# A change to a kernel

A Trainium2 kernel in raw Bass. Each change is traced through the code before it is run; then its result is given, and at the end why.

## The inputs

From the reference program:

~~~python
kernel_name = 'mk_decoder_postln_d1_seqx_r4_b80d73'
~~~

The reference program's inputs, by name, type and shape:

~~~text
x: float32 [2, 1024, 256]
ctx_1024: float32 [2, 64, 256]
mask_BxS2_ik0: int32 [2, 64]
L0_attn_qkv_w: float32 [768, 256]
L0_attn_qkv_b: float32 [768]
L0_attn_out_w: float32 [256, 256]
L0_attn_out_b: float32 [256]
L0_xattn_Wq: float32 [256, 256]
L0_xattn_Wk: float32 [256, 256]
L0_xattn_Wv: float32 [256, 256]
L0_xattn_Wo: float32 [256, 256]
L0_ffn_router_w: float32 [256, 16]
L0_ffn_router_b: float32 [16]
L0_ffn_w1: float32 [16, 256, 512]
L0_ffn_b1: float32 [16, 512]
L0_ffn_w2: float32 [16, 512, 256]
L0_ffn_b2: float32 [16, 256]
~~~

## The kernel

This version passes the check below. Parts that the changes do not touch are left out, as marked.

~~~python
from contextlib import ExitStack
import concourse.bass as bass
from concourse import mybir
from concourse.alu_op_type import AluOpType as ALU
F32 = mybir.dt.float32
F32R = mybir.dt.float32r
I32 = mybir.dt.int32
U32 = mybir.dt.uint32
ACT = mybir.ActivationFunctionType
AX = mybir.AxisListType
ds = bass.ds
P = 128
B, S, D = 2, 1024, 256
KD = D // P
NT = B * S // P
TPB = S // P
# ... lines 17 to 20 left out
LG = PAIRS * 2 * VW
E, K, I = 16, 4, 512
# ... lines 23 to 32 stand in the diff
    return t + 1 + BIAS
def freed(t):
    return t + 1
def upto(t, ahead):
    return min(t + ahead, NT - 1) if isinstance(t, int) else t + ahead
def pipeline(eng, n, stages):
    depth = max(skew for skew, _ in stages)
    first = depth + depth % 2 + 2
    pairs = (n - first) // 2
    def static(t):
        for skew, fn in stages:
            if 0 <= t - skew < n:
                fn(t - skew, (t - skew) % 2, (t - skew) // 2)
    for t in range(first):
        static(t)
    if pairs > 0:
        with eng.Fori(first // 2, first // 2 + pairs) as i:
            for q in range(2):
                for skew, fn in stages:
                    par = (q - skew) % 2
                    half = (q - skew - par) // 2
                    fn(i * 2 + (q - skew), par, i + half)
    for t in range(first + 2 * max(pairs, 0), n + depth):
# ... lines 56 to 63 stand in the diff
    w2_rows = w2.rearrange("e h d -> (e h) d")
    with ExitStack() as stack:
        names = []
        def sem(name):
            return stack.enter_context(nc.semaphore(name))
        def count(name):
            s = sem(name)
            names.append(s)
            return s
        def sb(name, shape, dt=F32, where=stack):
            return where.enter_context(nc.sbuf_tensor(name, shape, dt))
        ps = stack.enter_context(nc.psum_tensor("ps", [P, 8, 512], F32))
        ident = sb("ident", [P, P])
        ones = sb("ones", [P, P])
        tri = sb("tri", [P, P])
        iota16i = sb("iota16i", [P, E], I32)
        iota16 = sb("iota16", [P, E])
# ... lines 81 to 89 stand in the diff
        ve = sb("ve", [P, 2])
# ... lines 91 to 97 stand in the diff
        sid_i = sb("sid_i", [1, NSTEP], I32)
        sid = sb("sid", [1, NSTEP])
        early = ExitStack()
        def sbe(name, shape, dt=F32):
# ... lines 102 to 108 stand in the diff
        hide = sbe("hide", [1, B, SK])
        hide_r = sbe("hide_r", [1, B, HPC, SK], F32R)
# ... lines 111 to 120 left out
        kb = sbe("kb", [P, B * KD, HPC, SK])
        vb = sbe("vb", [P, B, PAIRS, 2 * VW])
# ... lines 123 to 129 stand in the diff
        cpT = sbe("cpT", [P, PAIRS, P])
        nmax = sbe("nmax", [P, 2])
# ... lines 132 to 147 left out
        ixf = sbe("ixf", [P, 2, K])
        wsum = sbe("wsum", [P, 2])
        winv = sbe("winv", [P, 2])
        oh = sbe("oh", [P, 2, K, E])
        mk = sbe("mk", [P, 2, E])
        pos = sbe("pos", [P, 2, E])
# ... lines 154 to 160 stand in the diff
        n_qkv = sbs("n_qkv", [P, 3 * KD, D])
        n_out = sbs("n_out", [P, KD, D])
# ... lines 163 to 170 left out
        kt = sbs("kt", [P, KD, P])
        setup.close()
        x1T = sbe("x1T", [P, KD, B * S])
        early.close()
        late = ExitStack()
        def sbl(name, shape, dt=F32):
            return sb(name, shape, dt, late)
        ends = sbl("ends", [P, E])
        ntile = sbl("ntile", [P, E])
        cnt = sbl("cnt", [P, E])
        cmp8 = sbl("cmp8", [P, E, CAP // SLOT])
        cmpe = sbl("cmpe", [P, E, E])
        past = sbl("past", [1, NSTEP, E])
# ... lines 184 to 198 stand in the diff
        b2f = sbl("b2f", [P, 2, D])
        w1_h, w1_l = sbl("w1_h", [P, 2, KD, I], F32R), sbl("w1_l", [P, 2, KD, I], F32R)
        w2_h, w2_l = sbl("w2_h", [P, 2, KI, D], F32R), sbl("w2_l", [P, 2, KI, D], F32R)
        gT_h, gT_l = sbl("gT_h", [P, 2, KD, SLOT], F32R), sbl("gT_l", [P, 2, KD, SLOT], F32R)
# ... lines 203 to 210 stand in the diff
        ld_w = sem("ld_w"); ld_wx = sem("ld_wx"); ld_c = sem("ld_c"); ld_zero = sem("ld_zero")
        ld_x = [sem("ld_x0"), sem("ld_x1")]
        c_pool = sem("c_pool"); c_dve = sem("c_dve"); c_pe = sem("c_pe"); c_act = sem("c_act")
        passed = sem("passed")
        c_mm = sem("c_mm"); z_ok = sem("z_ok")
        xT_ps = count("xT_ps"); sTh = count("sTh"); sTl = count("sTl"); v_ps = count("v_ps")
        vh = count("vh"); vl = count("vl"); xres = count("xres"); xTh = count("xTh"); xTl = count("xTl")
        q_ps = count("q_ps"); qh = count("qh"); ql = count("ql"); s_ps = count("s_ps")
# ... lines 219 to 222 left out
        cq_ps = count("cq_ps"); cqc = count("cqc"); cs_ps = count("cs_ps"); first_ok = sem("first_ok"); causal_ok = sem("causal_ok")
        cmx = count("cmx"); csub = count("csub"); cex = count("cex"); ctp = count("ctp"); cpc = count("cpc"); co_ps = count("co_ps")
        cinv = count("cinv"); co = count("co"); cot = count("cot"); coc = count("coc")
        cy = count("cy"); cres = count("cres"); cbns = count("cbns"); cbna = count("cbna")
# ... lines 227 to 235 stand in the diff
        f_w2 = [sem("f_w20"), sem("f_w21")]; f_b1 = [sem("f_b10"), sem("f_b11")]; f_b2 = [sem("f_b20"), sem("f_b21")]
# ... lines 237 to 245 stand in the diff
        def mm3(pe, o, ah, al, bh, bl, first, last):
            pe.matmul(o, ah, bh, start=first, stop=False)
            pe.matmul(o, ah, bl, start=False, stop=False)
            return pe.matmul(o, al, bh, start=False, stop=last)
# ... lines 250 to 252 left out
        def _(sp):
            for s in names:
                sp.sem_inc(s, BIAS)
            sp.dma_start(n_qkv[:], qkv_w.rearrange("(k p) c -> p k c", p=P)).then_inc(ld_w, 16)
            sp.dma_start(n_out[:], out_w.rearrange("(k p) c -> p k c", p=P)).then_inc(ld_w, 16)
            for n, w in enumerate((wq, wk, wv, wo)):
                sp.dma_start(n_x[:, n], w.rearrange("(k p) c -> p k c", p=P)).then_inc(ld_wx, 16)
            sp.dma_start(n_ctx[:], ctx.rearrange("b s d -> (b s) d")).then_inc(ld_wx, 16)
            def load_x(t, p, k):
                sp.wait_ge(xT_ps, freed(t))
                sp.wait_ge(xres, freed(t))
                sp.dma_start(xs[:, p], x_rows[ds(t * P, P), :]).then_inc(ld_x[p], 16)
            pipeline(sp, NT, [(0, load_x)])
# ... lines 266 to 280 stand in the diff
                sp.dma_start(w1f[:, p], w1_rows[ds(re * D, D), :].rearrange("(k p) h -> p k h", p=P)).then_inc(f_w1[p], 16)
                sp.wait_ge(w2h, freed(t))
                sp.wait_ge(w2l, freed(t))
                sp.dma_start(w2f[:, p], w2_rows[ds(re * I, I), :].rearrange("(p j) d -> p j d", j=KI)).then_inc(f_w2[p], 16)
                sp.wait_ge(gel, freed(t))
                sp.sem_inc(passed, 1)
                sp.dma_start(b1f[:, p], b1[ds(re, 1), :].rearrange("o (p j) -> (o p) j", j=KI)).then_inc(f_b1[p], 16)
            def load_b2(t, p, k):
                r = sp.value_load(tab[0:1, ds(t, 1), 1:2], min_val=0, max_val=E - 1)
# ... lines 290 to 298 stand in the diff
        @block.gpsimd
        def _(pool):
            pool.memset(ident[:], 0.0).then_inc(c_pool, 1)
            pool.memset(ones[:], 1.0).then_inc(c_pool, 1)
            pool.memset(tri[:], 1.0).then_inc(c_pool, 1)
            pool.memset(blk[:], 1.0).then_inc(c_pool, 1)
            pool.memset(mhalf[:], -0.5).then_inc(c_pool, 1)
            pool.memset(trie[:], 1.0).then_inc(c_pool, 1)
# ... lines 307 to 323 stand in the diff
                if isinstance(t, int) and t == 0:
                    pool.wait_ge(c_dve, VO_OK)
                pool.wait_ge(ld_x[p], 16 * k + 16)
                pool.tensor_tensor(x_all[:, ds(t, 1), :], xs[:, ds(p, 1), :], vo[:].unsqueeze(1), ALU.add).then_inc(xres, 1)
            pipeline(pool, NT, [(0, residual)])
            def root(t, p, k):
                pool.wait_ge(var, done(t))
# ... lines 331 to 337 stand in the diff
                    pool.wait_ge(first_ok, t + 1)
                    pool.affine_select(prob[:, p].rearrange("p (h k) -> p h k", k=SK), prob[:, p].rearrange("p (h k) -> p h k", k=SK),
                                       [[0, HEADS], [-1, SK]], ALU.is_ge, HIDDEN, base=0, channel_multiplier=1).then_inc(causal_ok, 1)
            def root2(t, p, k):
                pool.wait_ge(cvar, done(t))
# ... lines 343 to 375 stand in the diff
                for kc in range(KD):
                    for ko in range(KD):
# ... lines 378 to 384 stand in the diff
            for n in range(4):
                turn(1 + n, n_x[:, n])
# ... lines 387 to 436 left out
            pipeline(pe, NT, [(0, turn_x), (1, values)])
            pe.wait_ge(vl, done(NT - 1))
# ... lines 439 to 460 stand in the diff
                pe.wait_ge(ex, done(t))
                pe.wait_ge(ptl, freed(t) + 1)
                for kt in range(TPB):
                    mm = pe.transpose(ps[:, 4 + kt // 4, (kt % 4) * P:(kt % 4 + 1) * P],
                                      prob[:, p, kt * P:(kt + 1) * P], ident[:])
                mm.then_inc(tp, 1)
            def attend(t, p, k):
# ... lines 468 to 476 stand in the diff
                for kc in range(KD):
                    mm = pe.transpose(ps[:, 7, D + kc * P:D + (kc + 1) * P], xs[:, p, kc * P:(kc + 1) * P], ident[:])
                mm.then_inc(t1, 1)
            pipeline(pe, NT, [(2, turn_p), (1, scores), (3, turn_x1), (0, query), (2, attend)])
            pe.wait_ge(x1c, done(NT - 1))
            pe.wait_ge(c_dve, SETUP_DVE)
            def cquery(t, p, k):
# ... lines 484 to 489 left out
            def cscores(t, p, k):
# ... lines 491 to 496 left out
            def cturn_p(t, p, k):
# ... lines 498 to 503 left out
            def cattend(t, p, k):
# ... lines 505 to 511 left out
            def turn_o(t, p, k):
# ... lines 513 to 518 left out
            def project(t, p, k):
# ... lines 520 to 526 left out
            def turn_x2(t, p, k):
# ... lines 528 to 533 left out
            def logits(t, p, k):
# ... lines 535 to 540 left out
            def positions(t, p, k):
                pe.wait_ge(lmk, done(t))
                pe.wait_ge(lcar, freed(t) + 1)
# ... lines 544 to 551 stand in the diff
                pe.wait_ge(gtl, freed(t))
                for c in range(2):
# ... lines 554 to 580 left out
        def _(act):
# ... lines 582 to 591 left out
            act.activation(wqT[:].rearrange("p k c -> p (k c)"), ps[:, 1], ACT.Copy).then_inc(c_act, 1)
            act.wait_ge(c_pe, 5)
            act.activation(woT[:].rearrange("p k c -> p (k c)"), ps[:, 4], ACT.Copy).then_inc(c_act, 1)
            act.wait_ge(c_mm, 1)
            act.activation(a_h[:].rearrange("p k c -> p (k c)"), ps[:, 6], ACT.Copy).then_inc(c_act, 1)
            act.wait_ge(c_mm, 2)
            act.activation(wvo_h[:].rearrange("p k c -> p (k c)"), ps[:, 7], ACT.Copy).then_inc(c_act, 1)
            def x_high(t, p, k):
                act.wait_ge(xT_ps, done(t))
                act.wait_ge(v_ps, freed(t))
                act.activation(sT_h[:, p].rearrange("p k c -> p (k c)"), ps[:, p, 0:D], ACT.Copy).then_inc(sTh, 1)
                act.activation(xT_h[:, :, ds(t * P, P)], ps[:, p, 0:D].rearrange("p (k c) -> p k c", c=P), ACT.Copy).then_inc(xTh, 1)
            def v_high(t, p, k):
                act.wait_ge(v_ps, done(t))
# ... lines 606 to 615 stand in the diff
                act.wait_ge(tp, done(t))
                act.wait_ge(o_ps, freed(t) + 1)
                act.activation(pT_h[:].rearrange("p k c -> p (k c)"), ps[:, 4:6].rearrange("p b c -> p (b c)"),
                               ACT.Copy).then_inc(pth, 1)
            def exps(t, p, k):
                act.wait_ge(mxs, done(t))
                act.wait_ge(s_ps, done(t))
                act.wait_ge(tp, freed(t))
                act.wait_ge(ri, freed(t))
                act.activation(prob[:, p], ps[:, 2 * p:2 * p + 2].rearrange("p b c -> p (b c)"), ACT.Exp,
# ... lines 626 to 632 stand in the diff
                act.wait_ge(cq_ps, done(t))
                act.wait_ge(cs_ps, freed(t))
                act.activation(cq[:, p].rearrange("p k c -> p (k c)"), ps[:, 4, 0:D], ACT.Copy).then_inc(cqc, 1)
            def p_out(t, p, k):
                act.wait_ge(ctp, done(t))
                act.wait_ge(co_ps, freed(t) + 1)
                act.activation(cpT[:].rearrange("p k c -> p (k c)"), ps[:, 2:4].rearrange("p b c -> p (b c)"),
                               ACT.Copy).then_inc(cpc, 1)
            def o_out(t, p, k):
                act.wait_ge(cot, done(t))
                act.wait_ge(cy, freed(t) + 1)
                act.activation(oT[:].rearrange("p k c -> p (k c)"), ps[:, 6, 0:D], ACT.Copy).then_inc(coc, 1)
            def cexps(t, p, k):
                act.wait_ge(csub, done(t))
                act.activation(prob[:, p], prob[:, p], ACT.Exp, scale=0.25).then_inc(cex, 1)
            def x2_turned(t, p, k):
                act.wait_ge(t2, done(t))
                act.wait_ge(lg_ps, freed(t))
                act.activation(x2T[:, p].rearrange("p k c -> p (k c)"), ps[:, 6, D:2 * D], ACT.Copy).then_inc(x2t, 1)
            def keep_x2(t, p, k):
                act.wait_ge(x2, done(t))
                act.activation(x_all[:, ds(p * TPB + k, 1), :], xs[:, ds(p, 1), :], ACT.Copy)
# ... lines 655 to 665 stand in the diff
                act.activation(gT_h[:, p].rearrange("p k c -> p (k c)"), ps[:, p], ACT.Copy).then_inc(gth, 1)
            def gelus(t, p, k):
# ... lines 668 to 671 left out
                for j in range(KI):
                    ins = act.activation(hf[:, p, j], ps[:, 2 + 2 * p + j // 2, (j % 2) * SLOT:(j % 2 + 1) * SLOT],
                                         ACT.Gelu, bias=b1f[:, p, j:j + 1])
                ins.then_inc(gel, 1)
            def h_high(t, p, k):
# ... lines 677 to 686 stand in the diff
            def step(ins):
                n[0] += 1
                ins.then_inc(c_dve, 1)
# ... lines 690 to 702 left out
            for kc in range(KD):
                step(dve.tensor_copy(bvr[:, kc], bv[:, kc:kc + 1].broadcast_to([P, P])))
            dve.wait_ge(c_act, 3)
            low(a_l[:].rearrange(flat), ps[:, 6], a_h[:].rearrange(flat))
# ... lines 707 to 713 stand in the diff
            step(dve.tensor_scalar(hide[:], keep[0:1], -1.0, -HIDDEN, ALU.add, ALU.mult))
            dve.wait_ge(c_dve, n[0])
            for b in range(B):
# ... lines 717 to 750 left out
            def norm(t, p, src, dst, s_in, s_bn, s_ag, s_var, s_rst, s_out):
                dve.wait_ge(s_in, done(t))
                dve.bn_stats(bn[:, p], src).then_inc(s_bn, 1)
                dve.wait_ge(s_bn, done(t))
                dve.sem_inc(passed, 1)
                dve.bn_aggr(mv[:, p], bn[:, p]).then_inc(s_ag, 1)
                dve.wait_ge(s_ag, done(t))
                dve.tensor_scalar(ve[:, p:p + 1], mv[:, p, 1:2], EPS, None, ALU.add).then_inc(s_var, 1)
                dve.wait_ge(s_rst, done(t))
                dve.tensor_scalar(dst, src, mv[:, p, 0:1], rstd[:, p:p + 1], ALU.subtract, ALU.mult).then_inc(s_out, 1)
            dve.wait_ge(xres, done(NT - 1))
            def row_max(t, p, k):
                dve.wait_ge(s_ps, done(t))
                dve.wait_ge(ex, freed(t))
                dve.tensor_reduce(nmax[:, p:p + 1], ps[:, 2 * p:2 * p + 2].rearrange("p b c -> p (b c)"), AX.X, ALU.max).then_inc(mx, 1)
# ... lines 766 to 776 stand in the diff
                dve.wait_ge(o_ps, freed(t) + 1)
                dve.tensor_tensor(pT_l[:].rearrange(flat), ps[:, 4:6].rearrange("p b c -> p (b c)"), f(pT_h[:].rearrange(flat)),
                                  ALU.subtract).then_inc(ptl, 1)
            def finish(t, p, k):
                dve.wait_ge(ex, done(t))
                dve.reciprocal(rinv[:, p:p + 1], rsum[:, p:p + 1]).then_inc(ri, 1)
# ... lines 783 to 789 stand in the diff
            pipeline(dve, NT, [(3, finish), (2, p_low), (1, row_max), (0, q_low)])
# ... lines 791 to 795 left out
            def head_max(t, p, k):
# ... lines 797 to 800 left out
                dve.tensor_reduce(hmax[:, p], scored(t, p), AX.X, ALU.max).then_inc(cmx, 1)
            def sub_max(t, p, k):
# ... lines 803 to 807 left out
            def head_inv(t, p, k):
                dve.wait_ge(co_ps, done(t))
                dve.reciprocal(hinv[:, p].unsqueeze(2), pv[:, :, DK:VW]).then_inc(cinv, 1)
            def head_norm(t, p, k):
# ... lines 812 to 815 left out
            def residual2(t, p, k):
# ... lines 817 to 819 left out
            def stats2(t, p, k):
                dve.wait_ge(cres, done(t))
                dve.bn_stats(bn[:, p], yres[:, p]).then_inc(cbns, 1)
            def aggr2(t, p, k):
# ... lines 824 to 826 left out
            def var2(t, p, k):
# ... lines 828 to 834 left out
            def logits_out(t, p, k):
# ... lines 836 to 838 left out
            def logits_max(t, p, k):
# ... lines 840 to 847 left out
            def largest(t, p, k):
                dve.wait_ge(lpr, done(t))
                dve.sem_inc(passed, 1)
                dve.max(mx8[:, p], rp[:, p]).then_inc(l8, 1)
            def chosen(t, p, k):
                dve.wait_ge(l8, done(t))
                dve.sem_inc(passed, 1)
                dve.max_index(ix8[:, p], mx8[:, p], rp[:, p]).then_inc(li8, 1)
                dve.tensor_reduce(wsum[:, p:p + 1], mx8[:, p, 0:K], AX.X, ALU.add).then_inc(lws, 1)
                dve.wait_ge(li8, done(t))
                dve.tensor_copy(ixf[:, p], ix8[:, p, 0:K]).then_inc(lif, 1)
                dve.wait_ge(lws, done(t))
                dve.reciprocal(winv[:, p:p + 1], wsum[:, p:p + 1]).then_inc(lwi, 1)
# ... lines 861 to 867 stand in the diff
                dve.wait_ge(loh, done(t))
                dve.wait_ge(pos_ps, freed(t))
                dve.tensor_reduce(mk[:, p], oh[:, p].rearrange("p r e -> p e r"), AX.X, ALU.add).then_inc(lmk, 1)
            def rows_of(t, p, k):
# ... lines 872 to 874 left out
                dve.tensor_tensor(pos[:, p], ps[:, 7, D:D + E], carry[:], ALU.add).then_inc(lpos, 1)
            def next_rows(t, p, k):
                dve.wait_ge(pos_ps, done(t))
                dve.tensor_tensor(carry[:], ps[:, 7, D + E:D + 2 * E], carry[:], ALU.add).then_inc(lcar, 1)
            def pick_rows(t, p, k):
                dve.wait_ge(lpos, done(t))
                dve.tensor_tensor(ohp[:, p], oh[:, p], pos[:, p].unsqueeze(1).broadcast_to([P, K, E]), ALU.mult).then_inc(lohp, 1)
            def slots(t, p, k):
                dve.wait_ge(lohp, done(t))
                dve.tensor_reduce(slotf[:, p], ohp[:, p], AX.X, ALU.add).then_inc(lsl, 1)
            def indices(t, p, k):
                dve.wait_ge(lsl, done(t))
                for r in range(K):
# ... lines 888 to 896 stand in the diff
                m[0] += 1
                ins.then_inc(tb_pool, 1)
                dve.wait_ge(tb_pool, m[0])
            NB = CAP // SLOT
            dve.wait_ge(lcar, done(NT - 1))
# ... lines 902 to 907 left out
            tstep(dve.tensor_tensor(past[:], sid[:].unsqueeze(2).broadcast_to([1, NSTEP, E]),
                                    ends[0:1].unsqueeze(1).broadcast_to([1, NSTEP, E]), ALU.is_ge))
# ... lines 910 to 933 stand in the diff
                dve.tensor_copy(w1_h[:, p], w1f[:, p]).then_inc(w1h, 1)
                dve.wait_ge(w1h, done(t))
                dve.tensor_tensor(w1_l[:, p], w1f[:, p], f(w1_h[:, p]), ALU.subtract).then_inc(w1l, 1)
            def w2_high(t, p, k):
# ... lines 938 to 943 stand in the diff
                dve.tensor_tensor(gT_l[:, p].rearrange(flat), ps[:, p], f(gT_h[:, p].rearrange(flat)), ALU.subtract).then_inc(gtl, 1)
            def h_low(t, p, k):
                dve.wait_ge(hh, done(t))
                dve.wait_ge(yps, freed(t))
                dve.tensor_tensor(h_l[:, p], hf[:, p], f(h_h[:, p]), ALU.subtract).then_inc(hl, 1)
            def y_out(t, p, k):
# ... lines 950 to 977 stand in the diff
def kernel(**inputs):
# ... lines 979 to 991 left out
~~~

## The check

Each version is built for the chip and then run in the instruction-level simulator with its race detector on. The run must end, and the outputs must be finite and agree with the reference within bounds. A version can fail by a data race, a semaphore race, a deadlock, NaN or inf, wrong values, a read of memory that it has not written, or a refusal by the build. The simulator fills memory that was never written with NaN and refuses most reads of bytes that still belong to an earlier tile.

## Change 1, to the kernel above

~~~diff
--- before.py
+++ after.py
@@ -23,10 +23,13 @@
 KI = I // P
 CAP = B * S
 SLOT = 256
+RW = D + 16
+NOWHERE = B * S * K
 NSTEP = (B * S * K) // SLOT + E - 1
 EPS = 1e-5
 NEG = -10000.0
 HIDDEN = NEG * 4.0
+POOL_SETUP = 21
 VO_OK, SETUP_DVE = 18, 29
 BIAS = 2
 def done(t):
@@ -56,8 +59,8 @@
         static(t)
 def decoder_layer(nc, x, ctx, mask, qkv_w, qkv_b, out_w, out_b, wq, wk, wv, wo,
                   router_w, router_b, w1, b1, w2, b2, out):
-    xg_dram = nc.dram_tensor("expert_rows", [E * CAP, D], F32, kind="Internal").ap()
-    yg_dram = nc.dram_tensor("expert_out", [NSTEP * SLOT, D], F32, kind="Internal").ap()
+    xg_dram = nc.dram_tensor("expert_rows", [E * CAP + SLOT, RW], F32, kind="Internal").ap()
+    yg_dram = nc.dram_tensor("expert_out", [NOWHERE, D], F32, kind="Internal").ap()
     x_rows = x.rearrange("b s d -> (b s) d")
     out_rows = out.rearrange("b s d -> (b s) d")
     w1_rows = w1.rearrange("e d h -> (e d) h")
@@ -81,9 +84,6 @@
         mhalf = sb("mhalf", [P, 1])
         carry = sb("carry", [P, E])
         x_all = sb("x_all", [P, NT, D])
-        slot_all = sb("slot_all", [P, NT, K])
-        exp_all = sb("exp_all", [P, NT, K])
-        yrow_all = sb("yrow_all", [P, NT, K], U32)
         wts_all = sb("wts_all", [P, NT, K])
         bn = sb("bn", [P, 2, 6])
         mv = sb("mv", [P, 2, 2])
@@ -91,7 +91,7 @@
         rstd = sb("rstd", [P, 2])
         yres = sb("yres", [P, 2, D])
         xs = sb("xs", [P, 2, D])
-        tab = sb("tab", [1, NSTEP, 4], I32)
+        tab = sb("tab", [1, NSTEP, 2], I32)
         thr_i = sb("thr_i", [P, CAP // SLOT], I32)
         thr = sb("thr", [P, CAP // SLOT])
         trie = sb("trie", [P, E, E])
@@ -102,7 +102,8 @@
             return sb(name, shape, dt, early)
         a_h, a_l = sbe("a_h", [P, KD, D], F32R), sbe("a_l", [P, KD, D], F32R)
         wvo_h, wvo_l = sbe("wvo_h", [P, KD, D], F32R), sbe("wvo_l", [P, KD, D], F32R)
-        zeros = sbe("zeros", [P, 1, D])
+        zeros = sbe("zeros", [P, 1, RW])
+        home_i = sbe("home_i", [P, 2, K], I32)
         blk = sbe("blk", [P, HPC])
         mask_i = sbe("mask_i", [P, B, SK], I32)
         keep = sbe("keep", [P, B, SK])
@@ -123,7 +124,7 @@
         xT_h, xT_l = sbe("xT_h", [P, KD, B * S], F32R), sbe("xT_l", [P, KD, B * S], F32R)
         v_h, v_l = sbe("v_h", [P, NT, D], F32R), sbe("v_l", [P, NT, D], F32R)
         sT_h, sT_l = sbe("sT_h", [P, 2, KD, P], F32R), sbe("sT_l", [P, 2, KD, P], F32R)
-        q_h, q_l = sbe("q_h", [P, 2, KD, P], F32R), sbe("q_l", [P, 2, KD, P], F32R)
+        q_h, q_l = sbe("q_h", [P, KD, 2, P], F32R), sbe("q_l", [P, KD, 2, P], F32R)
         prob = sbe("prob", [P, 2, S])
         pT_h, pT_l = sbe("pT_h", [P, TPB, P], F32R), sbe("pT_l", [P, TPB, P], F32R)
         cq = sbe("cq", [P, 2, KD, P])
@@ -154,7 +155,7 @@
         ohp = sbe("ohp", [P, 2, K, E])
         slotf = sbe("slotf", [P, 2, K])
         idx = sbe("idx", [P, 2, K], U32)
-        xd = sbe("xd", [P, 2, D])
+        xd = sbe("xd", [P, 2, K, RW])
         setup = ExitStack()
         def sbs(name, shape, dt=F32):
             return sb(name, shape, dt, setup)
@@ -184,15 +185,12 @@
         past2 = sbl("past2", [1, NSTEP, E])
         es = sbl("es", [1, NSTEP])
         st = sbl("st", [1, NSTEP])
-        live = sbl("live", [1, NSTEP])
         row = sbl("row", [1, NSTEP])
-        delta = sbl("delta", [P, E])
-        first_row = sbl("first_row", [P, E])
-        owner = sbl("owner", [P, NT * K, E])
-        shift = sbl("shift", [P, NT * K, E])
-        moved = sbl("moved", [P, NT * K])
-        tabf = sbl("tabf", [1, NSTEP, 4])
-        xg = sbl("xg", [P, 2, 2, D])
+        tabf = sbl("tabf", [1, NSTEP, 2])
+        xg = sbl("xg", [P, 2, 2, RW])
+        home = sbl("home", [P, 2, 2])
+        home_on = sbl("home_on", [P, 2, 2])
+        home_row = sbl("home_row", [P, 2, 2], U32)
         w1f = sbl("w1f", [P, 2, KD, I])
         w2f = sbl("w2f", [P, 2, KI, D])
         b1f = sbl("b1f", [P, 2, KI])
@@ -203,8 +201,7 @@
         hf = sbl("hf", [P, 2, KI, SLOT])
         h_h, h_l = sbl("h_h", [P, 2, KI, SLOT], F32R), sbl("h_l", [P, 2, KI, SLOT], F32R)
         yb = sbl("yb", [P, 2, 2, D])
-        gat = sbl("gat", [P, 2, K, D])
-        gidx = sbl("gidx", [P, 2, K], U32)
+        gat = sbl("gat", [P, NT, K, D])
         acc = sbl("acc", [P, 2, K, D])
         ot = sbl("ot", [P, 2, D])
         late.close()
@@ -227,9 +224,9 @@
         cvar = count("cvar"); crst = count("crst"); x2 = count("x2")
         t2 = count("t2"); x2t = count("x2t"); lg_ps = count("lg_ps"); lgb = count("lgb"); lmx = count("lmx")
         lex = count("lex"); lin = count("lin"); lpr = count("lpr"); l8 = count("l8"); li8 = count("li8")
-        lif = count("lif"); lxa = count("lxa"); loh = count("loh"); lmk = count("lmk"); lws = count("lws"); lwi = count("lwi")
+        lif = count("lif"); loh = count("loh"); lmk = count("lmk"); lws = count("lws"); lwi = count("lwi")
         lw = count("lw"); pos_ps = count("pos_ps"); lpos = count("lpos"); lcar = count("lcar"); lohp = count("lohp"); lsl = count("lsl")
-        lidx = count("lidx"); xdc = count("xdc"); lall = count("lall")
+        lidx = count("lidx"); xdc = count("xdc"); dest = count("dest")
         sc_dma = [[sem(f"sc_dma{p}{r}") for r in range(K)] for p in range(2)]
         tb = sem("tb"); tb_pool = sem("tb_pool")
         f_x = [sem("f_x0"), sem("f_x1")]; f_w1 = [sem("f_w10"), sem("f_w11")]
@@ -237,9 +234,9 @@
         w1h = count("w1h"); w1l = count("w1l"); w2h = count("w2h"); w2l = count("w2l")
         gt = count("gt"); gth = count("gth"); gtl = count("gtl"); hps = count("hps"); gel = count("gel")
         hh = count("hh"); hl = count("hl"); yps = count("yps"); yok = count("yok")
-        st_y = [sem("st_y0"), sem("st_y1")]
-        gix = count("gix")
-        g_dma = [[sem(f"g_dma{p}{r}") for r in range(K)] for p in range(2)]
+        st_y = [[sem(f"st_y{p}{c}") for c in range(2)] for p in range(2)]
+        hm = count("hm"); hmon = count("hmon"); hmrow = count("hmrow")
+        g_dma = [sem("g_dma0"), sem("g_dma1")]
         ac = [count(f"ac{r}") for r in range(K)]
         ebns = count("ebns"); ebna = count("ebna"); evar = count("evar"); erst = count("erst"); eo = count("eo")
         st_o = [sem("st_o0"), sem("st_o1")]
@@ -266,15 +263,18 @@
             sp.wait_ge(z_ok, 1)
             with sp.Fori(0, E * CAP // (8 * P)) as i:
                 sp.dma_start(xg_dram[ds(i * (8 * P), 8 * P), :].rearrange("(p c) d -> p c d", c=8),
-                             zeros[:].broadcast_to([P, 8, D])).then_inc(ld_zero, 16)
+                             zeros[:].broadcast_to([P, 8, RW])).then_inc(ld_zero, 16)
+            sp.dma_start(xg_dram[E * CAP:E * CAP + SLOT, :].rearrange("(p c) d -> p c d", p=P),
+                         zeros[:].broadcast_to([P, SLOT // P, RW])).then_inc(ld_zero, 16)
             sp.wait_ge(tb, 1)
             for p in range(2):
                 for r in range(K):
                     sp.wait_ge(sc_dma[p][r], 16 * (NT // 2))
             def load_step(t, p, k):
-                rx = sp.value_load(tab[0:1, ds(t, 1), 0:1], min_val=0, max_val=E * CAP - SLOT)
+                rx = sp.value_load(tab[0:1, ds(t, 1), 0:1], min_val=0, max_val=E * CAP)
                 re = sp.value_load(tab[0:1, ds(t, 1), 1:2], min_val=0, max_val=E - 1)
                 sp.wait_ge(gt, freed(t))
+                sp.wait_ge(hm, freed(t))
                 sp.dma_start(xg[:, p], xg_dram[ds(rx, SLOT), :].rearrange("(c p) d -> p c d", p=P)).then_inc(f_x[p], 16)
                 sp.wait_ge(w1h, freed(t))
                 sp.wait_ge(w1l, freed(t))
@@ -290,9 +290,16 @@
                 sp.wait_ge(yok, freed(t))
                 sp.dma_start(b2f[:, p], b2[ds(r, 1), :].broadcast_to([P, D])).then_inc(f_b2[p], 16)
             pipeline(sp, NSTEP, [(0, load_step), (2, load_b2)])
+            for p in range(2):
+                for c in range(2):
+                    sp.wait_ge(st_y[p][c], 16 * ((NSTEP + 1 - p) // 2))
+            def load_results(t, p, k):
+                sp.dma_start(gat[:, ds(t, 1)].rearrange("p a r d -> p (a r d)"),
+                             yg_dram[ds(t * P * K, P * K), :].rearrange("(p r) d -> p (r d)", r=K)).then_inc(g_dma[p], 16)
             def store_out(t, p, k):
                 sp.wait_ge(eo, done(t))
                 sp.dma_start(out_rows[ds(t * P, P), :], ot[:, p]).then_inc(st_o[p], 16)
+            pipeline(sp, NT, [(0, load_results)])
             pipeline(sp, NT, [(0, store_out)])
             for p in range(2):
                 sp.wait_ge(st_o[p], 16 * (NT // 2))
@@ -307,17 +314,20 @@
             pool.iota(iota16i[:], [[1, E]], base=0, channel_multiplier=0).then_inc(c_pool, 1)
             pool.iota(thr_i[:], [[SLOT, CAP // SLOT]], base=0, channel_multiplier=0).then_inc(c_pool, 1)
             pool.iota(sid_i[:], [[1, NSTEP]], base=0, channel_multiplier=0).then_inc(c_pool, 1)
-            pool.wait_ge(c_pool, 9)
+            pool.memset(xd[:], 0.0).then_inc(c_pool, 1)
+            pool.iota(home_i[:], [[-TPB * P * K, 2], [-1, K]], base=NOWHERE + P * K, channel_multiplier=-K).then_inc(c_pool, 1)
+            pool.wait_ge(c_pool, 11)
             pool.affine_select(ident[:], ident[:], [[-1, P]], ALU.not_equal, 1.0, base=0, channel_multiplier=1).then_inc(c_pool, 1)
             pool.affine_select(tri[:], tri[:], [[1, P]], ALU.is_gt, 0.0, base=0, channel_multiplier=-1).then_inc(c_pool, 1)
             pool.affine_select(blk[:], blk[:], [[-DK, HPC]], ALU.is_ge, 0.0, base=0, channel_multiplier=1).then_inc(c_pool, 1)
             pool.affine_select(trie[:], trie[:], [[1, E], [-1, E]], ALU.is_ge, 0.0, base=0, channel_multiplier=0).then_inc(c_pool, 1)
-            pool.wait_ge(c_pool, 13)
+            pool.wait_ge(c_pool, 15)
             pool.affine_select(blk[:], blk[:], [[DK, HPC]], ALU.is_ge, 0.0, base=DK - 1, channel_multiplier=-1).then_inc(c_pool, 1)
             pool.tensor_copy(iota16[:], iota16i[:]).then_inc(c_pool, 1)
             pool.tensor_copy(thr[:], thr_i[:]).then_inc(c_pool, 1)
             pool.tensor_copy(sid[:], sid_i[:]).then_inc(c_pool, 1)
-            pool.wait_ge(c_pool, 17)
+            pool.tensor_copy(xd[:, :, :, D], home_i[:]).then_inc(c_pool, 1)
+            pool.wait_ge(c_pool, 20)
             pool.tensor_scalar(carry[:], iota16[:], float(CAP), 0.0, ALU.mult, ALU.add).then_inc(c_pool, 1)
             pool.memset(zeros[:], 0.0).then_inc(z_ok, 1)
             def residual(t, p, k):
@@ -331,7 +341,7 @@
                 pool.tensor_tensor(rstd[:, p:p + 1], ve[:, p:p + 1], mhalf[:], ALU.pow).then_inc(rst, 1)
             def keep_x1(t, p, k):
                 pool.wait_ge(x1, done(t))
-                pool.tensor_copy(x_all[:, ds(p * TPB + k, 1), :], xs[:, ds(p, 1), :]).then_inc(x1k, 1)
+                pool.tensor_copy(x_all[:, ds(t, 1), :], xs[:, ds(p, 1), :]).then_inc(x1k, 1)
             pipeline(pool, NT, [(0, root), (0, keep_x1)])
             def causal(t, p, k):
                 if isinstance(t, int) and t < B:
@@ -343,33 +353,32 @@
                 pool.tensor_tensor(rstd[:, p:p + 1], ve[:, p:p + 1], mhalf[:], ALU.pow).then_inc(crst, 1)
             def dispatch(t, p, k):
                 pool.wait_ge(lidx, done(t))
+                pool.wait_ge(dest, done(t))
                 pool.wait_ge(xdc, done(t))
                 pool.sem_inc(passed, 1)
                 for r in range(K):
                     pool.indirect_dma_start(
                         out=xg_dram, out_offset=bass.IndirectOffsetOnAxis(ap=idx[:, p, r:r + 1], axis=0),
-                        in_=xd[:, p], in_offset=None).then_inc(sc_dma[p][r], 16)
-            pool.wait_ge(ld_zero, 16 * (E * CAP // (8 * P)))
+                        in_=xd[:, p, r], in_offset=None).then_inc(sc_dma[p][r], 16)
+            pool.wait_ge(ld_zero, 16 * (E * CAP // (8 * P) + 1))
             pipeline(pool, NT, [(1, causal), (3, root2), (5, dispatch)])
             def split_w2(t, p, k):
                 pool.wait_ge(w2h, done(t))
                 pool.wait_ge(yps, freed(t))
                 pool.tensor_tensor(w2_l[:, p], w2f[:, p], f(w2_h[:, p]), ALU.subtract).then_inc(w2l, 1)
-            pipeline(pool, NSTEP, [(0, split_w2)])
-            for p in range(2):
-                pool.wait_ge(st_y[p], 16 * ((NSTEP + 1 - p) // 2))
-            def gather(t, p, k):
-                pool.wait_ge(gix, done(t))
-                pool.wait_ge(ac[K - 1], freed(t))
+            def results(t, p, k):
+                pool.wait_ge(yok, done(t))
+                pool.wait_ge(hmrow, done(t))
                 pool.sem_inc(passed, 1)
-                for r in range(K):
+                for c in range(2):
                     pool.indirect_dma_start(
-                        out=gat[:, p, r], out_offset=None, in_=yg_dram,
-                        in_offset=bass.IndirectOffsetOnAxis(ap=gidx[:, p, r:r + 1], axis=0)).then_inc(g_dma[p][r], 16)
+                        out=yg_dram, out_offset=bass.IndirectOffsetOnAxis(ap=home_row[:, p, c:c + 1], axis=0),
+                        in_=yb[:, p, c], in_offset=None, bounds_check=NOWHERE - 1, oob_is_err=False).then_inc(st_y[p][c], 16)
+            pipeline(pool, NSTEP, [(0, split_w2), (3, results)])
             def root3(t, p, k):
                 pool.wait_ge(evar, done(t))
                 pool.tensor_tensor(rstd[:, p:p + 1], ve[:, p:p + 1], mhalf[:], ALU.pow).then_inc(erst, 1)
-            pipeline(pool, NT, [(0, gather), (1, root3)])
+            pipeline(pool, NT, [(0, root3)])
         @block.tensor
         def _(pe):
             def turn(bank, w):
@@ -378,7 +387,7 @@
                         mm = pe.transpose(ps[:, bank, kc * D + ko * P:kc * D + (ko + 1) * P],
                                           w[:, ko, kc * P:(kc + 1) * P], ident[:])
                 mm.then_inc(c_pe, 1)
-            pe.wait_ge(c_pool, 18)
+            pe.wait_ge(c_pool, POOL_SETUP)
             pe.wait_ge(ld_w, 32)
             turn(0, n_out)
             pe.wait_ge(ld_wx, 80)
@@ -439,22 +448,24 @@
             pe.wait_ge(vh, done(NT - 1))
             pe.wait_ge(xTl, done(NT - 1))
             def query(t, p, k):
-                pe.wait_ge(ql, freed(t) + 1)
+                if p:
+                    return
+                pe.wait_ge(ql, freed(k) + 1)
                 for jc in range(KD):
                     for ic in range(KD):
-                        mm = mm3(pe, ps[:, 6, jc * P:(jc + 1) * P],
+                        mm = mm3(pe, ps[:, 6, jc * 2 * P:(jc + 1) * 2 * P],
                                  a_h[:, ic, jc * P:(jc + 1) * P], a_l[:, ic, jc * P:(jc + 1) * P],
-                                 xT_h[:, ic, ds(p * S + k * P, P)], xT_l[:, ic, ds(p * S + k * P, P)], ic == 0, ic == KD - 1)
+                                 xT_h[:, ic, ds(t * P, 2 * P)], xT_l[:, ic, ds(t * P, 2 * P)], ic == 0, ic == KD - 1)
                 mm.then_inc(q_ps, 1)
             def scores(t, p, k):
-                pe.wait_ge(ql, done(t))
-                pe.wait_ge(qh, done(t))
+                pe.wait_ge(ql, done(k))
+                pe.wait_ge(qh, done(k))
                 pe.wait_ge(ex, freed(t))
+                b = t // TPB
                 for jc in range(KD):
                     for kh in range(2):
-                        mm = mm3(pe, ps[:, 2 * p + kh, :], q_h[:, p, jc], q_l[:, p, jc],
-                                 xT_h[:, jc, p * S + kh * 512:p * S + (kh + 1) * 512],
-                                 xT_l[:, jc, p * S + kh * 512:p * S + (kh + 1) * 512],
+                        mm = mm3(pe, ps[:, 2 * p + kh, :], q_h[:, jc, p], q_l[:, jc, p],
+                                 xT_h[:, jc, ds(b * S + kh * 512, 512)], xT_l[:, jc, ds(b * S + kh * 512, 512)],
                                  jc == 0, jc == KD - 1)
                 mm.then_inc(s_ps, 1)
             def turn_p(t, p, k):
@@ -468,9 +479,11 @@
                 pe.wait_ge(ptl, done(t))
                 pe.wait_ge(pth, done(t))
                 pe.wait_ge(x1c, freed(t) + 1)
+                b = t // TPB
                 for kt in range(TPB):
-                    mm = mm3(pe, ps[:, 7, 0:D], pT_h[:, kt], pT_l[:, kt], v_h[:, p * TPB + kt], v_l[:, p * TPB + kt],
-                             kt == 0, kt == TPB - 1)
+                    mm = mm3(pe, ps[:, 7, 0:D], pT_h[:, kt], pT_l[:, kt],
+                             v_h[:, ds(b * TPB + kt, 1), :].rearrange("p a d -> p (a d)"),
+                             v_l[:, ds(b * TPB + kt, 1), :].rearrange("p a d -> p (a d)"), kt == 0, kt == TPB - 1)
                 mm.then_inc(o_ps, 1)
             def turn_x1(t, p, k):
                 pe.wait_ge(x1, done(t))
@@ -544,8 +557,8 @@
                 pe.wait_ge(cres, done(upto(t, 1)))
                 pe.matmul(ps[:, 7, D:D + E], tri[:], mk[:, p], start=True, stop=True)
                 pe.matmul(ps[:, 7, D + E:D + 2 * E], ones[:], mk[:, p], start=True, stop=True).then_inc(pos_ps, 1)
-            pipeline(pe, NT, [(2, cturn_p), (3, turn_o), (1, cscores), (4, turn_x2), (5, positions), (3, project),
-                              (4, logits), (2, cattend), (0, cquery)])
+            pipeline(pe, NT, [(1, cscores), (2, cturn_p), (3, turn_o), (4, turn_x2), (5, positions), (3, project),
+                              (0, cquery), (4, logits), (2, cattend)])
             pe.wait_ge(lcar, done(NT - 1))
             def turn_g(t, p, k):
                 pe.wait_ge(f_x[p], 16 * k + 16)
@@ -606,10 +619,12 @@
                 act.activation(v_h[:, ds(t, 1), :].rearrange("p a d -> p (a d)"), ps[:, 2 + p, 0:D], ACT.Copy).then_inc(vh, 1)
             pipeline(act, NT, [(0, x_high), (1, v_high)])
             def q_high(t, p, k):
-                act.wait_ge(q_ps, done(t))
-                act.wait_ge(s_ps, freed(t))
+                if p:
+                    return
+                act.wait_ge(q_ps, done(k))
+                act.wait_ge(s_ps, freed(t) + 1)
                 for jc in range(KD):
-                    ins = act.activation(q_h[:, p, jc], ps[:, 6, jc * P:(jc + 1) * P], ACT.Identity,
+                    ins = act.activation(q_h[:, jc].rearrange("p a c -> p (a c)"), ps[:, 6, jc * 2 * P:(jc + 1) * 2 * P], ACT.Identity,
                                          bias=u[:, jc:jc + 1])
                 ins.then_inc(qh, 1)
             def p_high(t, p, k):
@@ -626,7 +641,7 @@
                                bias=nmaxs[:, p:p + 1], scale=1.0 / 16.0, accum_out=rsum[:, p:p + 1]).then_inc(ex, 1)
             def x1_turned(t, p, k):
                 act.wait_ge(t1, done(t))
-                act.activation(x1T[:, :, ds(p * S + k * P, P)], ps[:, 7, D:2 * D].rearrange("p (k c) -> p k c", c=P),
+                act.activation(x1T[:, :, ds(t * P, P)], ps[:, 7, D:2 * D].rearrange("p (k c) -> p k c", c=P),
                                ACT.Copy).then_inc(x1c, 1)
             pipeline(act, NT, [(2, p_high), (3, x1_turned), (0, q_high), (1, exps)])
             def q_out(t, p, k):
@@ -655,11 +670,11 @@
                 if not (isinstance(t, int) and t < 2):
                     for r in range(K):
                         act.wait_ge(sc_dma[p][r], 16 * k)
-                act.activation(xd[:, p], xs[:, p], ACT.Copy).then_inc(xdc, 1)
+                act.activation(xd[:, p, :, 0:D], xs[:, p].unsqueeze(1).broadcast_to([P, K, D]), ACT.Copy).then_inc(xdc, 1)
             def rexps(t, p, k):
                 act.wait_ge(lmx, done(t))
                 act.activation(lexp[:, p], lg[:, p], ACT.Exp, bias=lmax[:, p:p + 1], accum_out=lsum[:, p:p + 1]).then_inc(lex, 1)
-            pipeline(act, NT, [(3, o_out), (2, p_out), (4, x2_turned), (4, keep_x2), (0, q_out), (1, cexps), (4, rexps)])
+            pipeline(act, NT, [(3, o_out), (4, x2_turned), (2, p_out), (1, cexps), (0, q_out), (4, rexps), (4, keep_x2)])
             def g_high(t, p, k):
                 act.wait_ge(gt, done(t))
                 act.wait_ge(hps, freed(t))
@@ -677,10 +692,7 @@
                 act.wait_ge(gel, done(t))
                 act.wait_ge(yps, freed(t))
                 act.activation(h_h[:, p], hf[:, p], ACT.Copy).then_inc(hh, 1)
-            def store_step(t, p, k):
-                act.wait_ge(yok, done(t))
-                act.dma_start(yg_dram[ds(t * SLOT, SLOT), :].rearrange("(c p) d -> p c d", p=P), yb[:, p]).then_inc(st_y[p], 16)
-            pipeline(act, NSTEP, [(4, store_step), (1, gelus), (0, g_high), (1, h_high)])
+            pipeline(act, NSTEP, [(1, gelus), (0, g_high), (1, h_high)])
         @block.vector
         def _(dve):
             n = [0]
@@ -707,7 +719,7 @@
             dve.wait_ge(c_act, 4)
             low(wvo_l[:].rearrange(flat), ps[:, 7], wvo_h[:].rearrange(flat))
             step(dve.tensor_scalar(keep[:], mask_i[:], 0.0, None, ALU.not_equal))
-            dve.wait_ge(c_pool, 18)
+            dve.wait_ge(c_pool, POOL_SETUP)
             step(dve.tensor_copy(one_r[:], ones[0:1]))
             step(dve.memset(vb[:], 0.0))
             dve.wait_ge(c_dve, n[0])
@@ -766,11 +778,13 @@
                 dve.wait_ge(mx, done(t))
                 dve.tensor_scalar(nmaxs[:, p:p + 1], nmax[:, p:p + 1], -1.0 / 16.0, None, ALU.mult).then_inc(mxs, 1)
             def q_low(t, p, k):
-                dve.wait_ge(qh, done(t))
-                dve.wait_ge(s_ps, freed(t))
+                if p:
+                    return
+                dve.wait_ge(qh, done(k))
+                dve.wait_ge(s_ps, freed(t) + 1)
                 for jc in range(KD):
-                    ins = dve.scalar_tensor_tensor(q_l[:, p, jc], ps[:, 6, jc * P:(jc + 1) * P], u[:, jc:jc + 1],
-                                                   f(q_h[:, p, jc]), ALU.add, ALU.subtract)
+                    ins = dve.scalar_tensor_tensor(q_l[:, jc].rearrange("p a c -> p (a c)"), ps[:, 6, jc * 2 * P:(jc + 1) * 2 * P], u[:, jc:jc + 1],
+                                                   f(q_h[:, jc].rearrange("p a c -> p (a c)")), ALU.add, ALU.subtract)
                 ins.then_inc(ql, 1)
             def p_low(t, p, k):
                 dve.wait_ge(pth, done(t))
@@ -783,7 +797,7 @@
                 dve.wait_ge(ri, done(t))
                 dve.wait_ge(o_ps, done(t))
                 dve.scalar_tensor_tensor(yres[:, p], ps[:, 7, 0:D], rinv[:, p:p + 1],
-                                         x_all[:, ds(p * TPB + k, 1), :].rearrange("p a d -> p (a d)"), ALU.mult, ALU.add).then_inc(res, 1)
+                                         x_all[:, ds(t, 1), :].rearrange("p a d -> p (a d)"), ALU.mult, ALU.add).then_inc(res, 1)
                 dve.wait_ge(t1, freed(t))
                 dve.wait_ge(x1k, freed(t))
                 norm(t, p, yres[:, p], xs[:, p], res, bns, bna, var, rst, x1)
@@ -861,7 +875,6 @@
                 dve.wait_ge(lif, done(t))
                 dve.tensor_tensor(oh[:, p], iota16[:].unsqueeze(1).broadcast_to([P, K, E]),
                                   ixf[:, p].unsqueeze(2).broadcast_to([P, K, E]), ALU.is_equal).then_inc(loh, 1)
-                dve.tensor_copy(exp_all[:, ds(p * TPB + k, 1), :].rearrange("p a r -> p (a r)"), ixf[:, p]).then_inc(lxa, 1)
                 dve.wait_ge(lwi, done(t))
                 dve.tensor_scalar(wts_all[:, ds(p * TPB + k, 1), :].rearrange("p a r -> p (a r)"), mx8[:, p, 0:K], winv[:, p:p + 1],
                                   None, ALU.mult).then_inc(lw, 1)
@@ -888,9 +901,9 @@
                     if not (isinstance(t, int) and t < 2):
                         dve.wait_ge(sc_dma[p][r], 16 * k)
                 dve.tensor_copy(idx[:, p], slotf[:, p]).then_inc(lidx, 1)
-                dve.tensor_copy(slot_all[:, ds(p * TPB + k, 1), :].rearrange("p a r -> p (a r)"), slotf[:, p]).then_inc(lall, 1)
-            pipeline(dve, NT, [(1, head_max), (1, sub_max), (2, head_inv), (3, residual2), (2, head_norm), (4, logits_out),
-                               (3, stats2), (4, logits_max), (5, rows_of), (3, aggr2), (5, next_rows), (3, var2), (5, pick_rows),
+                dve.tensor_scalar(xd[:, p, :, D], xd[:, p, :, D], -float(P * K), None, ALU.add).then_inc(dest, 1)
+            pipeline(dve, NT, [(1, head_max), (1, sub_max), (3, residual2), (3, stats2), (2, head_inv), (2, head_norm), (4, logits_out),
+                               (4, logits_max), (5, rows_of), (3, aggr2), (5, next_rows), (3, var2), (5, pick_rows),
                                (4, router_inv), (5, slots), (4, router_probs), (3, norm2), (5, indices), (4, largest), (4, chosen)])
             m = [0]
             def tstep(ins):
@@ -910,24 +923,12 @@
             tstep(dve.tensor_reduce(es[:], past[:], AX.X, ALU.add))
             tstep(dve.tensor_tensor(past2[:], past[:], ntile[0:1].unsqueeze(1).broadcast_to([1, NSTEP, E]), ALU.mult))
             tstep(dve.tensor_reduce(st[:], past2[:], AX.X, ALU.add))
-            tstep(dve.tensor_scalar(live[:], es[:], float(E), None, ALU.is_lt))
             tstep(dve.tensor_tensor(row[:], sid[:], st[:], ALU.subtract))
             tstep(dve.tensor_scalar(row[:], row[:], float(SLOT), None, ALU.mult))
             tstep(dve.scalar_tensor_tensor(row[:], es[:], float(CAP), row[:], ALU.mult, ALU.add))
-            tstep(dve.tensor_tensor(tabf[:, :, 0], row[:], live[:], ALU.mult))
+            tstep(dve.tensor_scalar(tabf[:, :, 0], row[:], float(E * CAP), None, ALU.min))
             tstep(dve.tensor_scalar(tabf[:, :, 1], es[:], float(E - 1), None, ALU.min))
-            tstep(dve.tensor_scalar(tabf[:, :, 2], tabf[:, :, 1], float(D), None, ALU.mult))
-            tstep(dve.tensor_scalar(tabf[:, :, 3], tabf[:, :, 1], float(I), None, ALU.mult))
             dve.tensor_copy(tab[:], tabf[:]).then_inc(tb, 1)
-            tstep(dve.tensor_tensor(first_row[:], ends[:], ntile[:], ALU.subtract))
-            tstep(dve.tensor_scalar(first_row[:], first_row[:], float(SLOT), None, ALU.mult))
-            tstep(dve.scalar_tensor_tensor(delta[:], iota16[:], -float(CAP), first_row[:], ALU.mult, ALU.add))
-            dve.wait_ge(lall, done(NT - 1))
-            tstep(dve.tensor_tensor(owner[:], iota16[:].unsqueeze(1).broadcast_to([P, NT * K, E]),
-                                    exp_all[:].rearrange("p t r -> p (t r)").unsqueeze(2).broadcast_to([P, NT * K, E]), ALU.is_equal))
-            tstep(dve.tensor_tensor(shift[:], owner[:], delta[:].unsqueeze(1).broadcast_to([P, NT * K, E]), ALU.mult))
-            tstep(dve.tensor_reduce(moved[:], shift[:], AX.X, ALU.add))
-            tstep(dve.tensor_tensor(yrow_all[:].rearrange("p t r -> p (t r)"), moved[:], slot_all[:].rearrange("p t r -> p (t r)"), ALU.add))
             def split_w1(t, p, k):
                 dve.wait_ge(f_w1[p], 16 * k + 16)
                 dve.wait_ge(hps, freed(t))
@@ -938,6 +939,14 @@
                 dve.wait_ge(f_w2[p], 16 * k + 16)
                 dve.wait_ge(yps, freed(t))
                 dve.tensor_copy(w2_h[:, p], w2f[:, p]).then_inc(w2h, 1)
+            def home_in(t, p, k):
+                dve.wait_ge(f_x[p], 16 * k + 16)
+                dve.wait_ge(hmon, freed(t))
+                dve.tensor_copy(home[:, p], xg[:, p, :, D]).then_inc(hm, 1)
+            def home_further(t, p, k):
+                dve.wait_ge(hm, done(t))
+                dve.wait_ge(hmrow, freed(t))
+                dve.tensor_copy(home_on[:, p], home[:, p]).then_inc(hmon, 1)
             def g_low(t, p, k):
                 dve.wait_ge(gth, done(t))
                 dve.wait_ge(hps, freed(t))
@@ -950,28 +959,42 @@
                 dve.wait_ge(yps, done(t))
                 dve.wait_ge(f_b2[p], 16 * k + 16)
                 if not (isinstance(t, int) and t < 2):
-                    dve.wait_ge(st_y[p], 16 * k)
+                    for c in range(2):
+                        dve.wait_ge(st_y[p][c], 16 * k)
+                dve.wait_ge(hmon, done(t))
+                dve.tensor_scalar(home_row[:, p], home_on[:, p], -1.0, float(NOWHERE), ALU.mult, ALU.add).then_inc(hmrow, 1)
                 dve.tensor_tensor(yb[:, p], ps[:, 6 + p].rearrange("p (c d) -> p c d", d=D),
                                   b2f[:, p].unsqueeze(1).broadcast_to([P, 2, D]), ALU.add).then_inc(yok, 1)
-            pipeline(dve, NSTEP, [(3, y_out), (1, w2_high), (0, split_w1), (0, g_low), (1, h_low)])
-            def stage_idx(t, p, k):
-                if not (isinstance(t, int) and t < 2):
-                    for r in range(K):
-                        dve.wait_ge(g_dma[p][r], 16 * k)
-                dve.tensor_copy(gidx[:, p], yrow_all[:, ds(t, 1), :].rearrange("p a r -> p (a r)")).then_inc(gix, 1)
-            def combine(t, p, k):
-                prev = x_all[:, ds(t, 1), :].rearrange("p a d -> p (a d)")
-                for r in range(K):
-                    dve.wait_ge(g_dma[p][r], 16 * k + 16)
+            pipeline(dve, NSTEP, [(3, y_out), (2, home_further), (0, home_in), (1, w2_high), (0, split_w1), (0, g_low), (1, h_low)])
+            def term(r):
+                def add(t, p, k):
                     if r:
+                        prev = acc[:, p, r - 1]
                         dve.wait_ge(ac[r - 1], done(t))
-                    dve.scalar_tensor_tensor(acc[:, p, r], gat[:, p, r], wts_all[:, ds(t, 1), r:r + 1].rearrange("p a r -> p (a r)"),
+                    else:
+                        prev = x_all[:, ds(t, 1), :].rearrange("p a d -> p (a d)")
+                        dve.wait_ge(g_dma[p], 16 * k + 16)
+                    dve.scalar_tensor_tensor(acc[:, p, r], gat[:, ds(t, 1), r].rearrange("p a d -> p (a d)"),
+                                             wts_all[:, ds(t, 1), r:r + 1].rearrange("p a r -> p (a r)"),
                                              prev, ALU.mult, ALU.add).then_inc(ac[r], 1)
-                    prev = acc[:, p, r]
+                return add
+            def stats3(t, p, k):
+                dve.wait_ge(ac[K - 1], done(t))
+                dve.bn_stats(bn[:, p], acc[:, p, K - 1]).then_inc(ebns, 1)
+            def aggr3(t, p, k):
+                dve.wait_ge(ebns, done(t))
+                dve.sem_inc(passed, 1)
+                dve.bn_aggr(mv[:, p], bn[:, p]).then_inc(ebna, 1)
+            def var3(t, p, k):
+                dve.wait_ge(ebna, done(t))
+                dve.tensor_scalar(ve[:, p:p + 1], mv[:, p, 1:2], EPS, None, ALU.add).then_inc(evar, 1)
+            def norm3(t, p, k):
+                dve.wait_ge(erst, done(t))
                 if not (isinstance(t, int) and t < 2):
                     dve.wait_ge(st_o[p], 16 * k)
-                norm(t, p, acc[:, p, K - 1], ot[:, p], ac[K - 1], ebns, ebna, evar, erst, eo)
-            pipeline(dve, NT, [(0, stage_idx), (1, combine)])
+                dve.tensor_scalar(ot[:, p], acc[:, p, K - 1], mv[:, p, 0:1], rstd[:, p:p + 1], ALU.subtract, ALU.mult).then_inc(eo, 1)
+            assert K == 4
+            pipeline(dve, NT, [(1, stats3), (0, term(0)), (1, aggr3), (0, term(1)), (1, var3), (0, term(2)), (0, term(3)), (1, norm3)])
 _INS = ['x', 'ctx_1024', 'mask_BxS2_ik0', 'L0_attn_qkv_w', 'L0_attn_qkv_b', 'L0_attn_out_w', 'L0_attn_out_b',
         'L0_xattn_Wq', 'L0_xattn_Wk', 'L0_xattn_Wv', 'L0_xattn_Wo', 'L0_ffn_router_w', 'L0_ffn_router_b',
         'L0_ffn_w1', 'L0_ffn_b1', 'L0_ffn_w2', 'L0_ffn_b2']
~~~

### Trace

1. Hunks in order.
- Constants: RW=272, NOWHERE=8192, POOL_SETUP=21.
- DRAM: `xg_dram` gains SLOT rows and a wider row. `yg_dram` becomes [8192, 256].
- SBUF: `slot_all`, `exp_all`, `yrow_all`, `gidx` and the shift tables go. `home*`, `home_i`, RW-wide `zeros`, `xd`, `xg`, and `gat` [P,16,4,256] come in. `q_h`/`q_l` are re-laid in tile pairs.
- Semaphores: `dest`, `hm`, `hmon`, `hmrow` are new; `st_y` is per (p,c); `g_dma` is one per parity.
- SP: an extra zero DMA, `hm` wait, `load_results`.
- Pool: two more setup ops and a `home_i` copy, a wider dispatch, a `results` scatter in place of the gather.
- PE/ACT/DVE: paired query, batch index `t // TPB`, stage reorders, `home_in`/`home_further`, split final stages.

2. Pool setup count. Six memsets and three iotas make 9; `xd` and `home_i` make 11; four selects 15; the select and four copies 20; `carry` 21. `POOL_SETUP = 21` matches, and `pool.wait_ge(c_pool, 11)` orders the `xd` memset before the copy into column D.

3. Home numbers. `home_i` holds 8192+512-4096p-r-4·partition. `dest` subtracts 512 before each dispatch. At k=0, p=0 the value is 8192-r-4·partition; at k=7, p=1 it is 8192-(15·512+4·partition+r). `home_row` = 8192-value gives tile·512+4·partition+r, from 0 to 8191, in the `(p r)` order that `load_results` reads. An empty row holds 0, gives 8192, and falls to `bounds_check=NOWHERE - 1, oob_is_err=False`. All 8192 rows get one writer each.

4. Can the `xd` column D update race dispatch? `indices` waits `sc_dma[p][r]` at 16·k from t=2, before the `tensor_scalar`; dispatch waits `dest`. ACT writes only `0:D`, behind the same waits. Closed by those lines.

5. Dead steps. es=16 makes row ≥ 32768, clipped to 32768. Rows 32768..33023 are zeroed by the added DMA, and Pool waits 16·(32+1) before any scatter. In bounds and written.

6. Paired query. For t=0, k=0: `ql >= 2` holds through BIAS. q_high at t=2 waits `s_ps >= 4`, which is done(1), so both tiles of pair 0 are consumed before `q_h` is rewritten. Query k=1 waits ql≥3=done(0), so bank 6 is drained. Scores(t=3) wait done(1), produced at t=2. Each jc group fills 256 columns and closes before the next one starts, so the bit clearing in bank 6 does no harm. In iteration T even, PE scores(T-1) precede query(T), and q_high(T) needs only these two: no cycle.

7. Tile indices. `finish`, `keep_x1` and `x1T` all move to t together, matching `residual`'s x_all[t]. The cross phase keeps p*TPB+k. PE waits `x1c` done(15) before it. The residual2 lines are left out.

8. Cross-phase order. residual2(T-3) needs project(T-3); PE reaches it after cscores(T-1), cturn_p(T-2), turn_o(T-3), turn_x2(T-4) and positions(T-5). Their inputs come from iteration T-1 or from ACT's leading `o_out`. head_inv(T-2) needs cattend(T-2), last on PE, fed by `p_out`. No cycle is visible. Bank waits of logits and cquery are left out, so nothing is claimed there.

9. Expert loop. DVE order is y_out(T-3), home_further(T-2), home_in(T). home_in(T) waits hmon done(T-2), set just before it. SP reloads `xg` behind `hm` freed, so column D is read first. y_out(T-2) waits scatter T-4, which Pool issues after split_w2(T-1); that needs w2h(T-1), made in DVE iteration T. Earlier, so no loop. `yb` and `home_row` are rewritten only after both `st_y[p][c]` reach 16·k, so at most one scatter is in flight per semaphore. Totals: 24 for p=0 and 23 for p=1 out of 47, as the SP loop demands.

10. Space. Late tiles: w1f 8, w2f 8, b2f 2, split weights 32, gT 8, hf 8, h 16, yb 4, xg 4.25, gat 64, acc 8, ot 2 and tables about 8.5 make about 173 KiB. Persistent tiles add about 24. About 197 is more than 5 KiB below the 208 KiB that the Trainium skill gives as usable.

11. Results loading. `load_results` has no wait in its body: `sp.dma_start(gat[:, ds(t, 1)]..., ...).then_inc(g_dma[p], 16)`, over 16 tiles. The loads for t=0, 2, 4, ..., 14 all increment g_dma[0]; the odd ones g_dma[1]. The reader is `dve.wait_ge(g_dma[p], 16 * k + 16)`: 16 at t=0, 32 at t=2, 64 at t=6, 128 at t=14. Can the wait for 16 be met without load 0?

12. Search for a closing line. Distinct `gat` slices remove the need for a buffer wait, and with it any wait holding load 2 until load 0 is consumed. The only SP waits ahead are on `st_y`, before the whole loop. So loads 0 and 2 are in flight together on one semaphore. The Trainium skill's DMA page says that up to 16 engines post completion parts independently, that two DMAs in flight sharing a semaphore let a wait of 16·(k+1) pass before DMA k lands, and that one issuing queue does not order completions. Thus 16 on g_dma[0] can include parts of load 2. Only the last wait, 128, equals a full total.

13. Contrast with the other streams. `ld_x` loads wait for `xT_ps` and `xres` freed; `f_x` waits for `gt` and `hm`; `f_w1`, `f_w2`, `f_b1`, `f_b2` wait for their consumers; `st_o` is waited before `ot` is rewritten. `ld_zero` and `ld_wx` put many DMAs in flight, but their printed waits ask for the whole total. `g_dma` is the only stream with several in flight and partial waits. The suspicion stands.

14. Last stages. term(0..3) chain through `ac`; stats3, aggr3, var3, norm3 trail one tile with their own waits. `mv[p]` is rewritten two tiles later, behind stats3's wait on `ac[K - 1]`, which is incremented by a term(3) that DVE issues after norm3. No further fault is seen.

15. Weighing. Routing arithmetic, pairing and expert ordering hold. The one exposed fault is in steps 11 and 12: partial waits on g_dma that increments of different loads can meet, present on every schedule since nothing orders the loads. The consequence on `gat` would be a stale read, but the ambiguous wait itself comes first. The forecast is a semaphore race; the remaining doubt is whether the detector treats loads of one queue as ordered.

Verdict before the run: it fails with a semaphore race (chance of passing: 20 in 100).

### Result

The version failed with a semaphore race.

~~~text
SemaphoreRace: DVE (I-5215) waits for semaphore $229 g_dma0 >= 16, which can be met by SP (I-722) (incremented it to 16) and also by SP (I-745) (incremented it to 48): on hardware the wait may pass after either.
~~~

## Trying a fix

Steps 11 and 12 found this: DVE's wait for `g_dma0 >= 16` is `term(0)`'s at t=0. SP's I-722 (to 16) and I-745 (to 48) are ungated `load_results` loads. Waiting for the parity's total, 128, leaves no uncounted increment and keeps every load ungated, without adding semaphores.

~~~diff
--- before.py
+++ after.py
@@ -974,5 +974,5 @@
                     else:
                         prev = x_all[:, ds(t, 1), :].rearrange("p a d -> p (a d)")
-                        dve.wait_ge(g_dma[p], 16 * k + 16)
+                        dve.wait_ge(g_dma[p], 16 * (NT // 2))
                     dve.scalar_tensor_tensor(acc[:, p, r], gat[:, ds(t, 1), r].rearrange("p a d -> p (a d)"),
                                              wts_all[:, ds(t, 1), r:r + 1].rearrange("p a r -> p (a r)"),
~~~

Each parity has eight loads, so 128 needs all of them and nothing increments the semaphore afterwards. No new deadlock appears: the loads wait only on `st_y` totals, and `store_out` follows them on SP without any load needing a DVE result. No space or semaphore is added. The cost is that `term(0)` starts only once its parity has landed. The remaining risk is a second fault in the final stages or wrong values that the first message hid. Chance of passing: 82 in 100.

The patched version passed the check.

The pass confirms that waiting for the whole total ends the ambiguity: each parity's count of 128 needs all eight loads; the patched version was not run on a chip. The fault is cured, with more order than needed, since tile 0 now waits for tile 14's load. The overlap of combining tiles with later loads of the same parity is given up. The separate `gat` slices and the unheld loads stay. The loads do need results of DVE's expert loop, through `yok` and the `st_y` totals; it is a result of DVE's final stages that no load needs.

## Why change 1 failed

The rule comes from the Trainium skill's DMA page: engines post their parts of the 16 independently, so with two DMAs in flight on one semaphore a partial count can pass before the earlier load has landed. Before the change, `gather` waited for `ac[K - 1]` before reusing a slot, which held each semaphore to one DMA in flight. A chip could let DVE read unloaded parts of `gat[:, 0]`; that harm was not run.

The trace in hindsight. Steps 11 and 12 decided it and hold: loads not held for their reader, partial waits, and one semaphore per parity. Step 15's open doubt, whether loads issued from one queue count as ordered, is settled by the message for this partial wait: the checker does not order the increments of I-722 and I-745. Step 8 rested partly on left-out lines, as it said, and step 7 left `residual2` open. The pass of the patched version shows that the simulator found no other failure there, the cross-phase reorder and paired query included. It does not settle them for a chip.

To carry over. When a change replaces loads that waited for their consumer with a stream of loads into separate slices, check, for every wait on less than the final total, that each increment the wait does not count is ordered after the wait or after the increments that it counts. Separate destination slices remove the buffer reuse, not the ambiguity of the count.
